# A change to a kernel

A Trainium2 kernel in raw Bass. Each change is traced through the code before it is run; then its result is given, and at the end why.

## The inputs

From the reference program:

~~~python
kernel_name = 'mk_adj_preln_d4_adj_256_5be0ea'
~~~

The reference program's inputs, by name, type and shape:

~~~text
x: float32 [4096, 256]
adj: int32 [4096, 4096]
L0_gnn_W: float32 [256, 256]
L0_gnn_a: float32 [4, 128]
L1_gnn_W: float32 [256, 256]
L1_gnn_a: float32 [512, 1]
L2_gnn_weights: float32 [4, 256, 64]
L2_gnn_biases: float32 [4, 64]
L2_gnn_phis: float32 [4, 128, 1]
L3_gnn_Wq: float32 [256, 256]
L3_gnn_bq: float32 [256]
L3_gnn_Wk: float32 [256, 256]
L3_gnn_bk: float32 [256]
L3_gnn_Wv: float32 [256, 256]
L3_gnn_bv: float32 [256]
~~~

## The kernel

This version passes the check below. Parts that the changes do not touch are left out, as marked.

~~~python
import concourse.bass as bass
from concourse import mybir
from contextlib import ExitStack
F32 = mybir.dt.float32
BF16 = mybir.dt.bfloat16
FP8 = mybir.dt.float8e4
I32 = mybir.dt.int32
I16 = mybir.dt.int16
ALU = mybir.AluOpType
ACT = mybir.ActivationFunctionType
AX = mybir.AxisListType.X
P = 128
N = 4096
D = 256
T = N // P
SLOTS = 24
EPS = 1e-5
GW = D + 8
REACH = 4900.0
DEEP = 5
PAST = 1e30
KS = (23, 14, 13, 12, 12, 11, 11, 10, 10, 10, 9, 9, 9, 9, 8, 8, 8, 8, 8, 7, 7, 7, 7, 6, 6, 6, 6, 5, 5, 5, 4, 3)
DOWN = tuple(range(T))
MIXED = (5, 6, 7, 8, 31, 28, 0, 11, 17, 29, 24, 10, 4, 9, 26, 18, 1, 3, 16, 14, 21, 13, 30, 2, 20, 12, 19, 27, 15, 25, 22, 23)
PAY = 2 * D + 8 + SLOTS
FLOATS = 30100
SPARED = 3
LAST = 14
AHEAD = 28
LATE = 4
SOON = 1 + P * (T - LATE)
EARLY = ((), (6,) * 4, (6,) * 4, (5,) * 4)
class Layer:
    def __init__(self, n, heads, slope, big, order):
        self.n, self.heads, self.slope, self.big, self.order = n, heads, slope, big, order
        self.hd = D // heads
        self.row = (D + 5, D + 2 + SLOTS // 2, D + 8, 2 * D)[n]
        self.slot = max(self.row, D + 8) if n < 3 else self.row
        self.at, self.after = [], []
LAYERS = [Layer(0, 4, 0.2, 1e30, DOWN), Layer(1, 1, 0.01, 9e15, DOWN), Layer(2, 4, 0.2, 1e9, DOWN),
          Layer(3, 4, None, None, MIXED)]
def lay_ring():
    spans, at = [], 0
    for L in LAYERS:
        for t in L.order:
            size = (KS[t] + 1) * L.slot + (D if L.n == 3 else 0)
            at = 0 if at + size > FLOATS else at
            past = [g + 1 for g, (a, b) in enumerate(spans) if a < at + size and b > at]
            L.after.append(max(past + [len(spans) - 7, 0]))
            L.at.append(at)
            spans.append((at, at + size))
            at += size
lay_ring()
def wide(ap, axis, n):
    a = ap.unsqueeze(axis)
    shape = list(a.shape)
    shape[axis] = n
    return a.to_broadcast(shape)
class Steps:
    def __init__(self, sem):
        self.sem, self.n = sem, 0
    def up(self):
        self.n += 1
        return self.n
def weight_loads(L, io, wx, bx, ab):
    out = []
    if L.n == 3:
        for j, w in enumerate("qkv"):
            out.append((wx[:, :, D * j:D * j + D], io["W" + w].rearrange("(k p) n -> p k n", p=P)))
            out.append((bx[0:1, D * j:D * j + D], io["b" + w].unsqueeze(0)))
        return out
    if L.n == 2:
        for k in range(2):
            out.append((wx[:, k, 0:D].rearrange("p (h f) -> p h f", h=4),
                        io["weights"][:, P * k:P * k + P, :].rearrange("h p f -> p h f")))
        out.append((bx[0:1, 0:D], io["biases"].rearrange("h f -> (h f)").unsqueeze(0)))
    else:
        out.append((wx[:, :, 0:D], io[f"W{L.n}"].rearrange("(k p) n -> p k n", p=P)))
    for s in range(2):
        if L.n == 0:
            v = io["a0"][:, 64 * s:64 * s + 64]
        elif L.n == 1:
            v = io["a1"][D * s:D * s + D, :].rearrange("n o -> o n")
        else:
            v = io["phis"][:, 64 * s:64 * s + 64, :].rearrange("h d o -> h (d o)")
        out.append((ab[:, s, :].rearrange("p (h d) -> p h d", h=L.heads), v.partition_broadcast(P)))
    return out
LOADS = (3, 3, 5, 6)
class Dense:
    def __init__(self, nc, ctx, own, io):
        self.io = io
        sem = lambda n: ctx.enter_context(nc.semaphore("g_" + n))
        self.load, self.store, self.made = sem("load"), sem("store"), sem("made")
        self.w_load, self.v_load = sem("w_load"), sem("v_load")
        self.vec, self.act, self.mat = sem("vec"), sem("act"), sem("mat")
        sb = lambda n, s, d=F32: own.enter_context(nc.sbuf_tensor("d_" + n, s, d))
        dr = lambda n, s: nc.dram_tensor("d_" + n, s, F32).ap()
        self.c16 = sb("c", [P, N])
        self.a16 = sb("a", [P, N])
        self.mk = sb("mk", [P, N])
        self.adj = sb("adj", [P, N], I32)
        self.srow = sb("srow", [P, N])
        self.cols = sb("cols", [P, N])
        self.v = sb("v", [P, T, D])
        self.kt = sb("kt", [P, 2, N])
        self.ident = sb("ident", [P, P])
        self.one = sb("one", [1, P])
        self.rowid = sb("rowid", [P, 1])
        self.rows_ = sb("rows", [P, T])
        self.wx = sb("wx", [P, 2, 3 * D])
        self.bx = sb("bx", [1, 3 * D])
        self.ab = sb("ab", [P, 2, D])
        self.x = sb("x", [P, D])
        self.h = sb("h", [P, D])
        self.hT = sb("hT", [P, 2, P])
        self.pr = sb("pr", [P, 3 * D])
        self.qT = sb("qT", [P, 2, P])
        self.y = sb("y", [P, D])
        self.st = sb("st", [P, 16])
        self.s = sb("s", [P, 4])
        self.xd = [io["x"]] + [dr(f"x{n}", [N, D]) for n in range(1, 4)] + [io["out"]]
        self.vd, self.hd = dr("vd", [N, D]), dr("hd", [N, D])
        self.sid, self.sjd = dr("sid", [N, 4]), dr("sjd", [4, N])
        self.qd, self.kd = dr("qd", [P, 2, N]), dr("kd", [P, 2, N])
        self.rd = dr("rd", [P, T])
    def parts(self, L):
        cols = 3 * D if L.n == 3 else D + 2 * L.heads
        return [(0, min(cols, 512), 1)] + ([(512, cols, 2)] if cols > 512 else [])
    def weight_steps(self, L):
        return 0 if L.n == 3 else (8 if L.n == 2 else 4)
    def project_steps(self, L):
        v = 6 + 1 + len(self.parts(L)) + (2 if L.n == 3 else 0)
        p = 1 + len(self.parts(L)) + (2 if L.n == 3 else 0)
        return v, p, {0: 3, 1: 4, 2: 3, 3: 3}[L.n]
    def mask_steps(self, L):
        return 9 if L.n == 3 else (3 if L.n == 2 else 2)
    def head_steps(self, L):
        return (8 if L.n == 3 else 3) + 2 + 8 + 2, (8 if L.n == 3 else 0) + 8 + 1
    def head_loads(self, L):
        return 0 if L.n == 3 else 1
    def attend_steps(self, L):
        v, p = self.head_steps(L)
        return (self.mask_steps(L) + 4 * v * (L.heads // 4) + (v if L.heads == 1 else 0) + self.end_steps(L),
                (8 if L.n == 3 else 0) + L.heads * p, L.heads + (1 if L.n == 0 else 0),
                1 + (1 if L.n in (2, 3) else 0) + (1 if L.n < 3 else 0) + L.heads * self.head_loads(L) + 1
                + (1 if L.n == 1 else 0))
    def end_steps(self, L):
        return {0: 3, 1: 2, 2: 1, 3: 1}[L.n]
    def gpsimd(self, e):
        e.memset(self.ident[:], 0.0).then_inc(self.made)
        e.wait_ge(self.made, 1)
        e.affine_select(out=self.ident[:], in_=self.ident[:], compare_op=ALU.not_equal, fill=1.0, base=0,
                        pattern=[[-1, P]], channel_multiplier=1).then_inc(self.made)
        e.memset(self.one[:], 1.0).then_inc(self.made)
        e.iota(self.rows_[:], [[P, T]], base=0, channel_multiplier=1,
               allow_small_or_imprecise_dtypes=True).then_inc(self.made)
        e.iota(self.cols[:], [[1, N]], base=0, channel_multiplier=0,
               allow_small_or_imprecise_dtypes=True).then_inc(self.made)
    def scalar(self, e):
# ... lines 160 to 165 left out
        for L in LAYERS:
# ... lines 167 to 170 left out
            with e.Fori(0, T) as i:
# ... lines 172 to 180 left out
                else:
                    H = L.heads
# ... lines 183 to 347 left out
    def tensor(self, e):
# ... lines 349 to 352 left out
        for L in LAYERS:
# ... lines 354 to 357 left out
            with e.Fori(0, T) as i:
# ... lines 359 to 363 left out
                for a, b, k in self.parts(L):
                    for c in range(2):
                        m = e.matmul(ps[k][:, 0:b - a], self.hT[:, c, :], self.wx[:, c, a:b], start=(c == 0),
                                     stop=(c == 1 and L.n < 2))
                    if L.n >= 2:
                        m = e.matmul(ps[k][:, 0:b - a], self.one[0:1, :], self.bx[0:1, a:b], start=False, stop=True)
# ... lines 370 to 416 left out
class Sparse:
    def __init__(self, nc, ctx, io, ps):
        self.io, self.ps = io, ps
        sem = lambda n: ctx.enter_context(nc.semaphore("s_" + n))
# ... lines 421 to 447 left out
        dr = lambda n, s, d=F32: nc.dram_tensor("s_" + n, s, d).ap()
# ... lines 449 to 452 left out
        def sb(n, s, d=F32, c=ctx):
            return c.enter_context(nc.sbuf_tensor("s_" + n, s, d))
# ... lines 455 to 492 left out
    def bank(self, b, a=0, n=512):
        return self.ps[:, 512 * b + a:512 * b + a + n]
    def rows(self, L, n):
        t = L.order[n]
        return self.ring[:, L.at[n]:L.at[n] + (KS[t] + 1) * L.slot].rearrange("p (k w) -> p k w", w=L.slot)
    def query(self, n):
        L = LAYERS[3]
        a = L.at[n] + (KS[L.order[n]] + 1) * L.slot
        return self.ring[:, a:a + D]
    def asked_for(self, n):
        return self.bank(4 if n % 2 == 0 else 6, 0, D)
    def total_y(self, n):
        return self.bank(2 + n % 2, 0, D)
    def landed(self, L, n):
        every = lambda M, c: sum(KS[M.order[m]] for m in range(c) if m % 8 == n % 8)
        return 16 * (sum(every(M, T) for M in LAYERS[0:L.n]) + every(L, n + 1))
    def own_landed(self, L, n):
        return 16 * ((4 * L.n + n // 8 + 1) if L.n < 3 else 12 + 2 * (n // 8 + 1))
    def units(self, l, n):
        return 16 + T * (l - 1) + n
    def norms(self, l, n):
        return 8 + T * (l - 1) + n
    def stored(self, l, n):
        return 128 * (l - 1) + (16 if l < 3 else 32) * (n // 4 + 1)
    def scores(self, L, n):
        k, H = KS[L.order[n]] + 1, L.heads
        part = lambda a: a[:, 0:k * H].rearrange("p (k h) -> p k h", h=H)
        return part(self.sc[:, n % 2, :]), part(self.bank(n % 2, 0, 96))
    def project_bank(self, n):
        return 7 if n % 2 == 0 else 5
    def sp_dma(self, e, out, src, sem):
        e.dma_start(out, src, allow_slow_non_contiguous=True).then_inc(sem, 16)
    def sp_weights(self, e, L):
        ab = self.tmp[:, 0, :].rearrange("p (s n) -> p s n", s=2)
        for out, src in weight_loads(L, self.io, self.wx, self.bx, ab):
            self.sp_dma(e, out, src, self.w_in)
    def sp_look(self, e):
# ... lines 530 to 533 left out
        for q in range(32):
            if q % 4 == 2 and q < 30:
                g = q // 4 + 1
                self.sp_dma(e, self.pay[:, 4 * g:4 * g + 4, 0:D], x[:, 4 * g:4 * g + 4, :], self.x_in[g])
# ... lines 538 to 555 left out
    def flag_i(self):
        return self.flag_t[0:1, :]
# ... lines 558 to 573 left out
    def sp_own(self, e, L, n):
# ... lines 575 to 582 left out
        if L.n == 0:
            self.sp_dma(e, g[:, k, 0:D + 8], self.pay_d[rows, D:2 * D + 8], self.own_in[n % 8])
        elif L.n == 3:
            self.sp_dma(e, g[:, k, :], self.tab_d[3][kept, :], self.own_in[n % 8])
            self.sp_dma(e, self.query(n), self.q_d[rows, :], self.own_in[n % 8])
# ... lines 588 to 627 left out
        e.wait_ge(self.made, 9)
        e.affine_select(out=incl[:, P:2 * P], in_=incl[:, 0:P], compare_op=ALU.is_gt, fill=-1.0, base=0,
                        pattern=[[1, P]], channel_multiplier=-1).then_inc(self.made)
        e.memset(self.past[:], 0.0).then_inc(self.made)
        e.wait_ge(self.made, 11)
        e.memset(self.past[0:1, D:D + 4], -PAST).then_inc(self.made)
        e.memset(self.past[0:1, D + 4:D + 5], 0.0).then_inc(self.made)
        e.iota(self.small[:, 0, :], [[P, T]], base=1, channel_multiplier=1,
               allow_small_or_imprecise_dtypes=True).then_inc(self.ruled)
        e.iota(self.ramp[:], [[-1, SLOTS], [0, T]], base=SLOTS, channel_multiplier=0,
               allow_small_or_imprecise_dtypes=True).then_inc(self.ruled)
        e.memset(self.eps[:], EPS).then_inc(self.ruled)
        for room in sorted(set(KS)):
            degrees = [d for d in range(1, SLOTS) if sum(k >= d for k in KS) == sum(k >= room for k in KS)]
            a, b = SLOTS - 1 - degrees[-1], SLOTS - degrees[0]
            e.memset(self.most[:, a:b], float(P * sum(k >= room for k in KS))).then_inc(self.ruled)
    def gp_send(self, e):
        e.wait_ge(self.ranked, 2)
        for t in range(T):
            if t % 4 == 0:
                e.wait_ge(self.picked, t // 4 + 1)
                e.wait_ge(self.tabbed, t + 4)
            e.indirect_dma_start(self.pay_d, bass.IndirectOffsetOnAxis(ap=self.rank_i[:, t:t + 1], axis=0),
                                 self.pay[:, t, :], None).then_inc(self.sent, 16)
    def gp_gather(self, e, L, n, a, b):
        t = L.order[n]
        g = self.rows(L, n)
        early = b < KS[t]
        if L.n == 0:
            e.wait_ge(self.listed, t // 8 + 1)
        if a == 0 and L.after[n]:
            e.wait_ge(self.agg, L.after[n])
        table = self.tab_d[L.n][0:SOON, :] if early else self.tab_d[L.n]
        for k in range(a, b):
            e.indirect_dma_start(g[:, k, 0:L.row], None, table,
                                 bass.IndirectOffsetOnAxis(ap=self.idx[:, t, k:k + 1], axis=0)).then_inc(self.gat[n % 8], 16)
    def gp_home(self, e, n):
        t = LAYERS[3].order[n]
        e.wait_ge(self.x_new, 3 * T + n + 1)
        e.indirect_dma_start(self.io["out"], bass.IndirectOffsetOnAxis(ap=self.home[:, t:t + 1], axis=0),
                             self.xs[:, t, :], None).then_inc(self.out, 16)
    def gp_layer(self, e, L):
        soon = len(EARLY[L.n])
        if L.n == 0:
            e.wait_ge(self.tab0_out, 16 * 5)
            e.wait_ge(self.rank_out, 16)
            e.wait_ge(self.past_out, 16 * 4)
        else:
            for j in range(4):
                e.wait_ge(self.tab_out[j], self.stored(L.n, T - LATE - 4 + j))
            if L.n == 1:
                e.wait_ge(self.lists_out, 16)
            for n in range(soon):
                if L.n == 1:
                    e.wait_ge(self.sorted, n + 1)
                self.gp_gather(e, L, n, 0, EARLY[L.n][n])
            for j in range(4):
                e.wait_ge(self.tab_out[j], self.stored(L.n, T - 4 + j))
            if L.n == 1:
                e.wait_ge(self.sorted, T)
        for n in range(T):
            self.gp_gather(e, L, n, EARLY[L.n][n] if n < soon else 0, KS[L.order[n]])
            if L.n == 3 and n >= 7:
                self.gp_home(e, n - 7)
        if L.n == 3:
            for n in range(T - 7, T):
                self.gp_home(e, n)
            e.wait_ge(self.out, 16 * T)
    def act_look(self, e):
        e.wait_ge(self.made, 3)
        e.activation(self.onesb[:], self.ones[:], ACT.Copy).then_inc(self.copied)
        e.wait_ge(self.shifted_w, 1)
        e.activation(self.bits[:, 0:8], self.bits_i[:].bitcast(F32), ACT.Copy).then_inc(self.copied)
        e.activation(self.bits[:, 8:9], self.ones[:, 0:1], ACT.Copy).then_inc(self.copied)
        e.wait_ge(self.made, 8)
        e.activation(self.wrow[:], self.wrow_f[:].rearrange("p r w -> p (r w)"), ACT.Copy).then_inc(self.copied)
        e.wait_ge(self.made, 10)
        e.activation(self.below[:], self.incl[:].rearrange("p d t -> p (d t)")[:, P:2 * P], ACT.Copy).then_inc(self.copied)
        for q in range(32):
            s, r, m = q // 4, q % 4, q // 2
            e.wait_ge(self.adj_in[r], 16 * (s + 1))
            if q >= 2:
                e.wait_ge(self.piled, q - 1)
            e.activation(self.a8[:, q % 2], self.adj[:, r], ACT.Copy, saturate=False).then_inc(self.conv)
            if r == 0:
                if s:
                    self.act_keys(e, s - 1)
                e.wait_ge(self.var_ok, s + 1)
                e.activation(self.st4[:, 36:40], self.st4[:, 32:36], ACT.Sqrt).then_inc(self.rooted)
                if m:
                    self.act_turned2(e, m - 1)
            elif r == 2:
                if m < LAST:
                    self.act_turned2(e, m - 1)
            else:
                if m and m - 1 < LAST:
                    self.act_rows2(e, m - 1)
                if m < LAST:
                    self.act_hidden2(e, m)
            if q == 19:
                w = self.wx[:, :, GW:GW + 2 * D]
                e.wait_ge(self.gw_in, 64)
                e.activation(w, w, ACT.Square).then_inc(self.squared)
                e.wait_ge(self.normsq, 1)
                e.activation(w[0:1, 0, :], self.bank(5)[0:1, :], ACT.Sqrt, scale=256.0).then_inc(self.rooted_w)
        self.act_keys(e, 7)
        for t in range(0, 2 * LAST, 7):
            self.act_table0(e, t, t + 7)
        for m in range(LAST, T // 2):
            self.act_hidden2(e, m)
            self.act_turned2(e, m)
            self.act_rows2(e, m)
        self.act_table0(e, 2 * LAST, T)
    def act_keys(self, e, s):
        words = self.ps[:, 0:2048].rearrange("p (j n) -> p j n", j=4)[:, :, 0:9 * T].rearrange("p j (r w) -> p j r w", w=9)
        e.wait_ge(self.piled, 4 * s + 4)
        if s >= 2:
            e.wait_ge(self.worded, s - 1)
        e.activation(self.piles[:, s % 2], words[:, :, :, 8], ACT.Copy).then_inc(self.keyed)
        e.activation(self.keys[:, s % 2].rearrange("p j (r w) -> p j r w", w=8), words[:, :, :, 0:8],
                     ACT.Copy).then_inc(self.keyed)
    def act_hidden2(self, e, m):
        st = self.st4
        e.wait_ge(self.normed, m // 2 + 1)
        e.wait_ge(self.turned, m)
        for j in range(2):
            t = 2 * m + j
            e.activation(self.hb[:, j, :], self.pay[:, t, 0:D], ACT.Relu, bias=st[:, 44 + t % 4:45 + t % 4],
                         scale=st[:, 40 + t % 4:41 + t % 4]).then_inc(self.hidden)
    def act_turned2(self, e, m):
        e.wait_ge(self.turned, m + 1)
        e.wait_ge(self.projected, 2 * m)
        e.activation(self.hT[:].rearrange("p j k m -> p (j k m)"), self.bank(6), ACT.Copy).then_inc(self.hT_ok)
    def act_rows2(self, e, m):
        for t in (2 * m, 2 * m + 1):
            e.wait_ge(self.projected, t + 1)
            e.activation(self.pay[:, t, D:2 * D + 8], self.bank(7, 0, D + 8), ACT.Copy).then_inc(self.tabbed)
    def act_table0(self, e, a, b):
        e.wait_ge(self.tabbed, b)
        e.dma_start(self.tab_d[0][0:N, :].rearrange("(t p) d -> p t d", p=P)[:, a:b, 0:D + 4],
                    self.pay[:, a:b, D:2 * D + 4], allow_slow_non_contiguous=True).then_inc(self.tab0_out, 16)
    def act_scale(self, e, l, n):
        st, a = self.stat[:, 16 * (n % 2):16 * (n % 2) + 16], self.as_
        e.wait_ge(self.var_ok, self.norms(l, n) + 1)
        e.activation(st[:, 8:9], st[:, 7:8], ACT.Ln, bias=self.eps[:]).then_inc(self.a)
        e.wait_ge(self.a, a.up())
        e.activation(st[:, 10:11], st[:, 8:9], ACT.Exp, scale=-0.5).then_inc(self.a)
        e.wait_ge(self.a, a.up())
        e.activation(st[:, 11:12], st[:, 12:13], ACT.Copy, scale=st[:, 10:11]).then_inc(self.a)
        e.wait_ge(self.a, a.up())
    def act_hidden(self, e, l, n):
        st = self.stat[:, 16 * (n % 2):16 * (n % 2) + 16]
        self.act_scale(e, l, n)
        if l == 1:
            if n >= 4:
                e.wait_ge(self.tab_out[n % 4], self.stored(1, n - 4))
            h = self.tb[:, n % 4, 0:D]
        else:
            e.wait_ge(self.turned, self.units(l, n) - 1)
            h = self.hb[:, n % 2, :]
        e.activation(h, self.xs[:, n, :], ACT.Relu, bias=st[:, 11:12], scale=st[:, 10:11]).then_inc(self.hidden)
    def act_turned(self, e, l, n):
        j = n % 2
        e.wait_ge(self.turned, self.units(l, n) + 1)
        e.wait_ge(self.projected, T * l + n - 1)
        if l == 3 and n > 1:
            e.wait_ge(self.q_proj, n - 1)
        e.activation(self.hT[:, j].rearrange("p k m -> p (k m)"), self.bank(6, 0, D), ACT.Copy).then_inc(self.hT_ok)
    def act_row(self, e, l, n):
        L = LAYERS[l]
        H = L.heads
        tb, o = self.tb[:, n % 4, :], self.bank(self.project_bank(n))
        rows, kept = slice(P * n, P * n + P), slice(P * n + 1, P * n + P + 1)
        e.wait_ge(self.projected, T * l + n + 1)
        if l > 1:
            e.wait_ge(self.tab_out[n % 4], self.stored(l, n - 4) if n >= 4 else self.stored(l - 1, 28 + n))
        if l == 1:
            e.activation(tb[:, D:D + 2], o[:, D:D + 2], ACT.Copy).then_inc(self.tabbed)
        elif l == 2:
            e.activation(tb[:, 0:D + 2 * H], o[:, 0:D + 2 * H], ACT.Copy).then_inc(self.tabbed)
        else:
            e.wait_ge(self.q_proj, n + 1)
            e.activation(tb[:, 2 * D:3 * D], self.bank(4, 0, D), ACT.Copy, scale=-0.125)
            e.activation(tb[:, 0:2 * D], o, ACT.Copy).then_inc(self.tabbed)
        e.wait_ge(self.tabbed, T * l + n + 1)
        if l < 3:
            e.dma_start(self.tab_d[l][kept, 0:D + 2 * H], tb[:, 0:D + 2 * H],
                        allow_slow_non_contiguous=True).then_inc(self.tab_out[n % 4], 16)
        else:
            e.dma_start(self.tab_d[3][kept, :], tb[:, 0:2 * D],
                        allow_slow_non_contiguous=True).then_inc(self.tab_out[n % 4], 16)
            e.dma_start(self.q_d[rows, :], tb[:, 2 * D:3 * D],
                        allow_slow_non_contiguous=True).then_inc(self.tab_out[n % 4], 16)
    def act_exp(self, e, L, n):
        s, p = self.scores(L, n)
        j = n % 2
        e.wait_ge(self.scored, T * L.n + n + 1)
        for h in range(L.heads):
            m = e.activation(p[:, :, h], s[:, :, h], ACT.Exp, bias=self.least[:, j, h:h + 1], scale=-1.0,
                             accum_out=self.total[:, j, h:h + 1])
        m.then_inc(self.p_ok)
    def act_below(self, e, n):
        em = self.em[:, n % 2, :]
        e.wait_ge(self.agg, n + 1)
        e.activation(em, self.total_y(n), ACT.Relu, scale=-1.0).then_inc(self.ex_in)
        e.wait_ge(self.ex_in, n + 1)
        e.activation(em, em, ACT.Exp, scale=-1.0).then_inc(self.ex_out)
    def act_asked(self, e, n):
        L = LAYERS[3]
        e.wait_ge(self.own_in[n % 8], self.own_landed(L, n))
        if n > 1:
            e.wait_ge(self.scored, 3 * T + n - 1)
        e.activation(self.asked_for(n), self.query(n), ACT.Copy).then_inc(self.asked)
    def act_spare(self, e, n):
        L = LAYERS[3]
        g, p = self.rows(L, n), self.few[:, n % 2]
        e.wait_ge(self.spare_ok, n + 1)
        for k in range(SPARED):
            for h in range(4):
                v = g[:, k, D + 64 * h:D + 64 * h + 64]
                m = e.activation(v, v, ACT.Copy, scale=p[:, k, h:h + 1])
        m.then_inc(self.spared)
    def act_layer(self, e, L):
        l = L.n + 1
        e.preload_act_table_set("natural_log_exp_and_others")
        if l == 1:
            e.wait_ge(self.ruled, 3 + len(set(KS)))
        if l == 4:
            self.act_asked(e, 0)
            self.act_asked(e, 1)
        for n in range(T):
            if l > 1 or n == 0 or n >= AHEAD:
                self.act_exp(e, L, n)
            if l == 1 and n + 1 < AHEAD:
                self.act_exp(e, L, n + 1)
            if l == 4:
                if n + 2 < T:
                    self.act_asked(e, n + 2)
                if n:
                    self.act_spare(e, n - 1)
                continue
            if n and l == 1:
                self.act_below(e, n - 1)
            if n > 1:
                self.act_row(e, l, n - 2)
            if n:
                self.act_hidden(e, l, n - 1)
                self.act_turned(e, l, n - 1)
        if l == 1:
            self.act_below(e, T - 1)
        if l < 4:
            self.act_hidden(e, l, T - 1)
            self.act_row(e, l, T - 2)
            self.act_turned(e, l, T - 1)
            self.act_row(e, l, T - 1)
        else:
            self.act_spare(e, T - 1)
    def vec_weights(self, e, L):
        wx, bx, tmp, vs, H = self.wx, self.bx, self.tmp, self.vs, L.heads
        e.wait_ge(self.w_in, 16 * sum(LOADS[0:L.n + 1]))
        if L.n == 3:
            b = bx[0:1, 0:3 * D]
            e.tensor_copy(self.bs[0:1, :], b).then_inc(self.v)
            e.wait_ge(self.v, vs.up())
            e.tensor_tensor(b, b, self.bs[0:1, :], ALU.subtract).then_inc(self.v)
            e.wait_ge(self.v, vs.up())
            e.tensor_copy(self.bias_part(1), b).then_inc(self.bs_ok)
            e.wait_ge(self.bs_ok, 1)
            e.tensor_tensor(b, b, self.bias_part(1), ALU.subtract).then_inc(self.v)
            e.wait_ge(self.v, vs.up())
            e.tensor_copy(self.bias_part(2), b).then_inc(self.bs_ok)
            return
        ab = tmp[:, 0, :].rearrange("p (s n) -> p s n", s=2)
        prod = tmp[:, 1, :].rearrange("p (k n) -> p k n", k=2)
        for s in (1, 0):
            dst = D + (H if s == 0 else 0)
            e.tensor_tensor(prod, wx[:, :, 0:D], wide(ab[:, s, :], 1, 2), ALU.mult).then_inc(self.v)
            e.wait_ge(self.v, vs.up())
            e.tensor_reduce(wx[:, :, dst:dst + H], prod.rearrange("p k (h d) -> p k h d", h=H), AX,
                            ALU.add).then_inc(self.v)
            e.wait_ge(self.v, vs.up())
            if L.n == 2:
                e.tensor_tensor(prod[0:1, 0, :], bx[0:1, 0:D], ab[0:1, s, :], ALU.mult).then_inc(self.v)
                e.wait_ge(self.v, vs.up())
                e.tensor_reduce(bx[0:1, dst:dst + H], prod[0:1, 0, :].rearrange("p (h d) -> p h d", h=H), AX,
                                ALU.add).then_inc(self.v)
                e.wait_ge(self.v, vs.up())
        e.nop().then_inc(self.w_ok)
    def bias_part(self, n):
        return self.tmp[0:1, n, 0:384].bitcast(BF16)
    def vec_stats(self, e, l, n):
        vs, st = self.vs, self.stat[:, 16 * (n % 2):16 * (n % 2) + 16]
        e.bn_stats(st[:, 0:6], self.xs[:, n, :]).then_inc(self.v)
        e.wait_ge(self.v, vs.up())
        e.wait_ge(self.hidden, T * l + n - 1)
        e.bn_aggr(st[:, 6:8], st[:, 0:6]).then_inc(self.v)
        e.wait_ge(self.v, vs.up())
        e.tensor_scalar(st[:, 12:13], st[:, 6:7], -1.0, None, ALU.mult).then_inc(self.var_ok)
    def vec_look(self, e):
        e.wait_ge(self.made, 7)
        e.tensor_copy(self.bits_i[:], self.bits_f[:]).then_inc(self.v)
        e.wait_ge(self.v, self.vs.up())
        e.tensor_scalar(self.bits_i[:], self.bits_i[:], 23, None, ALU.logical_shift_left).then_inc(self.shifted_w)
        self.vec_weights(e, LAYERS[0])
        for s in range(9):
            if s < 8:
                self.vec_norm4(e, s)
            if s:
                self.vec_words(e, s - 1)
            if s == 7:
                self.vec_degrees(e, 7)
                self.vec_rank(e)
            if s:
                self.vec_decode(e, s - 1)
                self.vec_pick(e, s - 1)
            if s == 5:
                self.vec_bound(e)
        self.vec_decide(e)
    def vec_norm4(self, e, s):
        st, vs = self.st4, self.vs
        mv = st[:, 24:32].rearrange("p (j s) -> p j s", j=4)
        e.wait_ge(self.x_in[s], 16)
        e.wait_ge(self.hidden, 4 * s)
        for j in range(4):
            e.bn_stats(st[:, 6 * j:6 * j + 6], self.pay[:, 4 * s + j, 0:D]).then_inc(self.v)
            vs.up()
        for j in range(4):
            e.wait_ge(self.v, vs.n - 3)
            e.bn_aggr(mv[:, j, :], st[:, 6 * j:6 * j + 6]).then_inc(self.v)
            vs.up()
        e.wait_ge(self.v, vs.n)
        e.tensor_scalar(st[:, 32:36], mv[:, :, 1], EPS, None, ALU.add).then_inc(self.var_ok)
        e.wait_ge(self.rooted, s + 1)
        e.reciprocal(st[:, 40:44], st[:, 36:40]).then_inc(self.v)
        e.wait_ge(self.v, vs.up())
        e.scalar_tensor_tensor(st[:, 44:48], mv[:, :, 0], -1.0, st[:, 40:44], ALU.mult, ALU.mult).then_inc(self.normed)
    def vec_largest(self, e, to, values):
        vs, at = self.vs, [0] * 4
        for step in range(5):
            for j in range(4):
                if step:
                    e.wait_ge(self.v, at[j])
                a = 4 * step
                if step % 2 == 0:
                    e.max(to[:, j, a:a + 8], values[:, j, :]).then_inc(self.v)
                else:
                    e.match_replace(values[:, j, :], to[:, j, a - 4:a + 4], values[:, j, :], 0.0).then_inc(self.v)
                at[j] = vs.up()
        e.wait_ge(self.v, vs.n)
    def vec_degrees(self, e, s):
        e.wait_ge(self.keyed, 2 * s + 1)
        e.tensor_reduce(self.deg[:, 4 * s:4 * s + 4], self.piles[:, s % 2], AX, ALU.add).then_inc(self.v)
        e.wait_ge(self.v, self.vs.up())
    def vec_words(self, e, s):
        e.wait_ge(self.keyed, 2 * s + 2)
        self.vec_largest(e, self.w24, self.keys[:, s % 2])
        if s < 7:
            e.tensor_reduce(self.deg[:, 4 * s:4 * s + 4], self.piles[:, s % 2], AX, ALU.add).then_inc(self.worded)
            if s == 6:
                e.wait_ge(self.worded, 7)
    def vec_rank(self, e):
        vs = self.vs
        flat = lambda a: a.rearrange("p d t -> p (d t)")
        incl, hot, ones = self.incl[:], self.hot[:], SLOTS * T
        every, before = self.ps[:, 0:ones], self.ps[:, 1024:1024 + ones]
        e.wait_ge(self.ruled, 3 + len(set(KS)))
        e.tensor_tensor(hot, self.ramp[:], wide(self.deg[:], 1, SLOTS), ALU.is_equal).then_inc(self.hot_ok)
        e.wait_ge(self.placed, 1)
        e.tensor_tensor_scan(flat(incl), every, flat(hot), 0.0, ALU.add, ALU.max).then_inc(self.v)
        e.wait_ge(self.v, vs.up())
        e.tensor_tensor(self.fits[:], incl[:, 0:SLOTS - 1, T - 1], self.most[:], ALU.is_le).then_inc(self.v)
        e.wait_ge(self.v, vs.up())
        e.tensor_tensor(flat(incl), flat(incl), before, ALU.add).then_inc(self.v)
        e.wait_ge(self.v, vs.up())
        e.tensor_tensor(incl, incl, hot, ALU.mult).then_inc(self.v)
        e.wait_ge(self.v, vs.up())
        e.tensor_reduce(self.rank_f[:], incl.rearrange("p d t -> p t d"), AX, ALU.add).then_inc(self.ranked)
        e.wait_ge(self.ranked, 1)
        e.tensor_copy(self.rank_i[:], self.rank_f[:]).then_inc(self.ranked)
        e.wait_ge(self.ranked, 2)
        e.tensor_scalar(self.rank_f[:], self.rank_f[:], -1.0, float(N), ALU.mult, ALU.add).then_inc(self.ranked)
    def vec_decode(self, e, s):
        vs = self.vs
        K = self.w24[:].rearrange("p j n -> p (j n)")
        wi, wf, base, rest = self.wi[:], self.wf[:], self.base[:], self.rest[:]
        rest3 = rest.rearrange("p (j n) -> p j n", j=4)
        top, exp = self.top, self.exp
        all_ = lambda x: x.rearrange("p j i n -> p (j i n)")
        e.tensor_copy(wi, K).then_inc(self.v)
        e.wait_ge(self.v, vs.up())
        e.tensor_scalar(wi, wi, 255, None, ALU.bitwise_and).then_inc(self.v)
        e.wait_ge(self.v, vs.up())
        e.tensor_copy(wf, wi).then_inc(self.v)
        e.wait_ge(self.v, vs.up())
        e.tensor_scalar(base, wf, 16.0, -134.0, ALU.mult, ALU.add).then_inc(self.v)
        vs.up()
        e.tensor_tensor(rest, K, wf, ALU.subtract).then_inc(self.v)
        e.wait_ge(self.v, vs.up())
        for i in range(DEEP):
            e.tensor_scalar(top[:, :, i, :].bitcast(I32), rest3.bitcast(I32), 0x7F800000, None,
                            ALU.bitwise_and).then_inc(self.v)
            e.wait_ge(self.v, vs.up())
            if i < DEEP - 1:
                e.tensor_tensor(rest3, rest3, top[:, :, i, :], ALU.subtract).then_inc(self.v)
                e.wait_ge(self.v, vs.up())
        e.tensor_scalar(all_(exp[:]), all_(top[:]).bitcast(I32), 23, None, ALU.logical_shift_right).then_inc(self.v)
        e.wait_ge(self.v, vs.up())
        e.tensor_tensor(top[:], exp[:], wide(base.rearrange("p (j n) -> p j n", j=4), 2, DEEP), ALU.add).then_inc(self.v)
        e.wait_ge(self.v, vs.up())
        e.scalar_tensor_tensor(self.cand[:].rearrange("p j c -> p (j c)"), all_(exp[:]), 0.0, all_(top[:]), ALU.is_gt,
                               ALU.mult).then_inc(self.v)
        e.wait_ge(self.v, vs.up())
    def vec_pick(self, e, s):
        vs, sm, of = self.vs, self.small, slice(4 * s, 4 * s + 4)
        lst, flat, to = self.lst[:], self.flat[:], self.pay[:, of, 2 * D + 8:PAY]
        own = sm[:, 0, of]
        self.vec_largest(e, lst, self.cand)
        e.tensor_scalar(flat, lst, 0.0, None, ALU.is_gt).then_inc(self.v)
        e.wait_ge(self.v, vs.up())
        e.tensor_reduce(sm[:, 1, of], flat, AX, ALU.add).then_inc(self.v)
        e.wait_ge(self.v, vs.up())
        e.wait_ge(self.ruled, 1)
        e.tensor_tensor(flat, lst, wide(own, 2, SLOTS), ALU.is_equal).then_inc(self.v)
        e.wait_ge(self.v, vs.up())
        e.tensor_reduce(sm[:, 2, of], flat, AX, ALU.add).then_inc(self.v)
        vs.up()
        e.tensor_copy(to[:, :, SLOTS - 1:SLOTS], own.unsqueeze(2)).then_inc(self.v)
        e.wait_ge(self.v, vs.up())
        e.tensor_tensor(flat, lst, wide(own, 2, SLOTS), ALU.is_gt).then_inc(self.v)
        e.wait_ge(self.v, vs.up())
        e.tensor_tensor(flat, flat, lst, ALU.mult).then_inc(self.v)
        e.wait_ge(self.v, vs.up())
        e.tensor_tensor(to[:, :, 0:SLOTS - 1], flat[:, :, 0:SLOTS - 1], lst[:, :, 1:SLOTS], ALU.max).then_inc(self.picked)
    def vec_bound(self, e):
        vs, w, b = self.vs, self.wx[:, :, GW:GW + 2 * D], self.bx[0:1, GW:GW + 2 * D]
        g = self.stat[0:1, 56:60]
        e.wait_ge(self.rooted_w, 1)
        e.scalar_tensor_tensor(b, b, -1.0, b, ALU.mult, ALU.max).then_inc(self.v)
        e.wait_ge(self.v, vs.up())
        e.tensor_tensor(b, b, w[0:1, 0, :], ALU.add).then_inc(self.v)
        e.wait_ge(self.v, vs.up())
        e.tensor_tensor(b[:, 0:D], b[:, 0:D], b[:, D:2 * D], ALU.mult).then_inc(self.v)
        e.wait_ge(self.v, vs.up())
        e.tensor_reduce(g, b[:, 0:D].rearrange("p (h d) -> p h d", h=4), AX, ALU.add).then_inc(self.v)
        e.wait_ge(self.v, vs.up())
        e.reduce_max(self.stat[0:1, 60:61], g, AX).then_inc(self.v)
        e.wait_ge(self.v, vs.up())
        e.tensor_scalar(self.stat[0:1, 61:62], self.stat[0:1, 60:61], 8.0 * REACH, None, ALU.is_le).then_inc(self.v)
        vs.up()
# ... lines 1077 to 1109 left out
    def vec_scores(self, e, L, n):
        vs, H, k, j = self.vs, L.heads, KS[L.order[n]], n % 2
        s, g = self.scores(L, n)[0], self.rows(L, n)
        mine = g[:, k, D + H:D + 2 * H]
        e.wait_ge(self.own_in[n % 8], self.own_landed(L, n))
        e.wait_ge(self.gat[n % 8], self.landed(L, n))
        e.scalar_tensor_tensor(s, g[:, :, D:D + H], -1.0, wide(mine, 1, k + 1), ALU.mult, ALU.subtract).then_inc(self.v)
        e.wait_ge(self.v, vs.up())
        e.scalar_tensor_tensor(s, s, L.slope, s, ALU.mult, ALU.min).then_inc(self.v)
        e.wait_ge(self.v, vs.up())
        e.tensor_reduce(self.least[:, j, 0:H], s.rearrange("p k h -> p h k"), AX, ALU.min).then_inc(self.scored)
# ... lines 1121 to 1135 left out
    def normals(self, L, n):
        return T * {0: 0, 2: 1, 3: 2}[L.n] + n + 1
    def vec_normal(self, e, L, n):
        vs, H, k, j = self.vs, L.heads, KS[L.order[n]], n % 2
        p, total = self.scores(L, n)[1], self.total[:, j, 0:H]
        e.wait_ge(self.p_ok, T * L.n + n + 1)
        e.reciprocal(total, total).then_inc(self.v)
        e.wait_ge(self.v, vs.up())
        if L.n == 3:
            a = SPARED
            e.tensor_tensor(self.few[:, j], p[:, 0:a], wide(total, 1, a), ALU.mult).then_inc(self.spare_ok)
            e.tensor_tensor(p[:, a:], p[:, a:], wide(total, 1, k + 1 - a), ALU.mult).then_inc(self.normal)
        elif L.n != 1:
            e.tensor_tensor(p, p, wide(total, 1, k + 1), ALU.mult).then_inc(self.normal)
    def vec_places(self, e, n):
# ... lines 1151 to 1174 left out
    def soonest(self, t):
        return max([EARLY[L.n][L.order.index(t)] for L in LAYERS[1:] if L.order.index(t) < len(EARLY[L.n])] + [0])
    def vec_mutual(self, e, n):
        vs = self.vs
        k = KS[n]
        theirs = self.rows(LAYERS[1], n)[:, 0:k, D + 2:D + 2 + SLOTS // 2].bitcast(I16)
        met = self.met[:, 0:k, :]
        e.tensor_scalar(met, theirs, self.vals[:, n, SLOTS - 1:SLOTS], None, ALU.is_equal).then_inc(self.v)
        e.wait_ge(self.v, vs.up())
        e.tensor_reduce(self.hits[:, n, 0:k], met, AX, ALU.add).then_inc(self.v)
        vs.up()
    def sym_i(self):
        return self.missed[0:1, 1:2].bitcast(I32)
# ... lines 1188 to 1204 left out
    def pieces(self, L, n):
        a, b = SPARED if L.n == 3 else 0, KS[L.order[n]] + 1
        c = (a + b + 1) // 2
        return [(a, c), (c, b)] if c < b else [(a, b)]
    def vec_weigh(self, e, L, n):
        H, v0 = L.heads, D if L.n == 3 else 0
        p, parts = self.scores(L, n)[1], self.pieces(L, n)
        if L.n == 1:
            e.wait_ge(self.p_ok, T + n + 1)
        else:
            e.wait_ge(self.normal, self.normals(L, n))
        for a, b in parts:
            g = self.rows(L, n)[:, a:b, v0:v0 + D].rearrange("p k (h d) -> p k h d", h=H)
            e.tensor_tensor(g, g, wide(p[:, a:b], 3, L.hd), ALU.mult).then_inc(self.weighed, 2 // len(parts))
    def vec_finish(self, e, L, n):
        vs, t = self.vs, L.order[n]
        x, y = self.xs[:, t, :], self.total_y(n)
        e.wait_ge(self.agg, T * L.n + n + 1)
        if L.n == 0:
            e.wait_ge(self.xs_in[t // 4], 16)
            e.wait_ge(self.ex_out, n + 1)
            e.scalar_tensor_tensor(x, y, 0.0, x, ALU.max, ALU.add).then_inc(self.v)
            e.wait_ge(self.v, vs.up())
            e.scalar_tensor_tensor(x, self.em[:, n % 2, :], -1.0, x, ALU.add, ALU.add).then_inc(self.x_new)
        elif L.n == 1:
            e.scalar_tensor_tensor(x, y, self.total[:, n % 2, 0:1], x, ALU.mult, ALU.add).then_inc(self.x_new)
        else:
            e.tensor_tensor(x, x, y, ALU.add).then_inc(self.x_new)
        e.wait_ge(self.x_new, T * L.n + n + 1)
    def vec_apart(self, e, n):
        x = self.xs[:, n, :]
        e.wait_ge(self.tabbed, T + n + 1)
        e.tensor_tensor(x, x, self.bank(self.project_bank(n), 0, D), ALU.add).then_inc(self.hw_ok)
    def vec_layer(self, e, L):
        l = L.n + 1
        if L.n == 0:
            self.vec_lists(e)
        if L.n == 1:
            e.wait_ge(self.hw_ok, T)
        if L.n == 2:
            self.vec_symmetric(e)
        if L.n == 3:
            self.vec_last(e, L)
            return
        self.vec_weights(e, LAYERS[l])
        for n in range(T):
            if L.n or n == 0 or n >= AHEAD:
                self.vec_scores(e, L, n)
            if L.n == 0 and (n == 0 or n >= AHEAD):
                self.vec_places(e, n)
            if L.n == 0 and n + 1 < AHEAD:
                self.vec_scores(e, L, n + 1)
                self.vec_places(e, n + 1)
            if L.n == 1:
                self.vec_mutual(e, n)
            if n and (L.n or n >= AHEAD):
                self.vec_finish(e, L, n - 1)
                self.vec_stats(e, l, n - 1)
            self.vec_normal(e, L, n)
            self.vec_weigh(e, L, n)
            if n and L.n == 0 and n < AHEAD:
                self.vec_finish(e, L, n - 1)
                self.vec_stats(e, l, n - 1)
            if L.n == 0 and n > 1:
                self.vec_apart(e, n - 2)
        self.vec_finish(e, L, T - 1)
        self.vec_stats(e, l, T - 1)
        if L.n == 0:
            self.vec_apart(e, T - 2)
            self.vec_apart(e, T - 1)
    def vec_last(self, e, L):
        for n in range(T):
            self.vec_dots(e, n)
            if n:
                self.vec_normal(e, L, n - 1)
                self.vec_weigh(e, L, n - 1)
            if n > 1:
                self.vec_finish(e, L, n - 2)
        self.vec_normal(e, L, T - 1)
        self.vec_weigh(e, L, T - 1)
        self.vec_finish(e, L, T - 2)
        self.vec_finish(e, L, T - 1)
    def pe_look(self, e):
        e.wait_ge(self.copied, 5)
        for q in range(32):
            s, r, m = q // 4, q % 4, q // 2
            e.wait_ge(self.conv, q + 1)
            if r == 0:
                e.wait_ge(self.keyed, 2 * s)
                for j in range(4):
                    e.matmul(self.bank(j, 0, 9 * T), self.onesb[0:1, :], self.wrow[:], start=True, stop=False)
            for b in range(8):
                for j in range(4):
                    a = 9 * (8 * r + b)
                    x = e.matmul(self.bank(j, a, 9), self.a8[:, q % 2, b, P * j:P * j + P], self.bits[:], start=False,
                                 stop=(8 * r + b == T - 1))
            x.then_inc(self.piled)
            if r % 2 and m < LAST:
                self.pe_hidden2(e, m)
            elif r % 2 == 0 and m and m - 1 < LAST:
                self.pe_project2(e, m - 1)
            if q == 19:
                w = self.wx[:, :, GW:GW + 2 * D]
                e.wait_ge(self.squared, 1)
                for c in range(2):
                    x = e.matmul(self.bank(5)[0:1, :], self.ones[:, 0:1], w[:, c, :], start=(c == 0), stop=(c == 1))
                x.then_inc(self.normsq)
        hot = self.hot[:].rearrange("p d t -> p (d t)")
        e.wait_ge(self.keyed, 16)
        e.wait_ge(self.hot_ok, 1)
        for a, b in ((0, 512), (512, SLOTS * T)):
            e.matmul(self.ps[:, a:b], self.onesb[:], hot[:, a:b], start=True, stop=True)
        for a, b in ((0, 512), (512, SLOTS * T)):
            x = e.matmul(self.ps[:, 1024 + a:1024 + b], self.below[:], hot[:, a:b], start=True, stop=True)
        x.then_inc(self.placed)
        for m in range(LAST, T // 2):
            self.pe_hidden2(e, m)
            self.pe_project2(e, m)
        e.wait_ge(self.voted, 1)
        e.matmul(self.bank(4, 0, 1)[0:1, :], self.stat[:, 63:64], self.ones[:, 0:1], start=True,
                 stop=True).then_inc(self.votes)
    def pe_hidden2(self, e, m):
        e.wait_ge(self.hidden, 2 * m + 2)
        e.wait_ge(self.hT_ok, m)
        for j in range(2):
            for k in range(2):
                x = e.transpose(self.bank(6, D * j + P * k, P), self.hb[:, j, P * k:P * k + P], self.ident[:])
        x.then_inc(self.turned)
    def pe_project2(self, e, m):
        cols = D + 8
        e.wait_ge(self.hT_ok, m + 1)
        e.wait_ge(self.w_ok, 1)
        for t in (2 * m, 2 * m + 1):
            e.wait_ge(self.tabbed, t)
            for k in range(2):
                x = e.matmul(self.bank(7, 0, cols), self.hT[:, t % 2, k, :], self.wx[:, k, 0:cols], start=(k == 0),
                             stop=(k == 1))
            x.then_inc(self.projected)
    def pe_hidden(self, e, l, n):
        j = n % 2
        h = self.tb[:, n % 4, 0:D] if l == 1 else self.hb[:, j, :]
        e.wait_ge(self.hidden, T * l + n + 1)
        e.wait_ge(self.hT_ok, self.units(l, n))
        for k in range(2):
            x = e.transpose(self.bank(6, P * k, P), h[:, P * k:P * k + P], self.ident[:])
        x.then_inc(self.turned)
    def pe_project(self, e, l, n):
        j, cols = n % 2, D + 2 * LAYERS[l].heads
        o = self.bank(self.project_bank(n))
        if n == 0:
            if l == 3:
                e.wait_ge(self.bs_in, 32)
            else:
                e.wait_ge(self.w_ok, l + 1)
        e.wait_ge(self.hT_ok, self.units(l, n) + 1)
        e.wait_ge(self.tabbed, max(T, T * l + n - 1))
        if l == 1 and n > 1:
            e.wait_ge(self.hw_ok, n - 1)
        if l == 2 and n == 0:
            e.wait_ge(self.hw_ok, T)
        if l == 3:
            for k in range(2):
                e.matmul(o, self.hT[:, j, k, :], self.wx[:, k, D:3 * D], start=(k == 0), stop=False)
            e.matmul(o, self.onesb[0:3, :], self.bs[:, D:3 * D], start=False, stop=True).then_inc(self.projected)
            q = self.bank(4, 0, D)
            e.wait_ge(self.tabbed, T * l + n)
            for k in range(2):
                e.matmul(q, self.hT[:, j, k, :], self.wx[:, k, 0:D], start=(k == 0), stop=False)
            e.matmul(q, self.onesb[0:3, :], self.bs[:, 0:D], start=False, stop=True).then_inc(self.q_proj)
            return
        for k in range(2):
            x = e.matmul(o[:, 0:cols], self.hT[:, j, k, :], self.wx[:, k, 0:cols], start=(k == 0), stop=(k == 1 and l == 1))
        if l == 2:
            x = e.matmul(o[:, 0:cols], self.ones[0:1, :], self.bx[0:1, 0:cols], start=False, stop=True)
        x.then_inc(self.projected)
    def pe_sum(self, e, L, n):
        g, y, g0 = self.rows(L, n), self.total_y(n), T * L.n + n
        v0, b = D if L.n == 3 else 0, KS[L.order[n]] + 1
        parts = self.pieces(L, n)
        if g0 > 1:
            e.wait_ge(self.x_new, g0 - 1)
        for i, (a, c) in enumerate(parts):
            e.wait_ge(self.weighed, 2 * g0 + (i + 1) * (2 // len(parts)))
            for k in range(a, c):
                x = e.matmul(y, self.ident[:], g[:, k, v0:v0 + D], start=(k == parts[0][0]), stop=(k == b - 1 and L.n < 3))
            if i == 0 and n and L.n in (1, 2):
                self.pe_hidden(e, L.n + 1, n - 1)
        if L.n == 3:
            e.wait_ge(self.spared, n + 1)
            for k in range(SPARED):
                x = e.matmul(y, self.ident[:], g[:, k, v0:v0 + D], start=False, stop=(k == SPARED - 1))
        x.then_inc(self.agg)
    def pe_layer(self, e, L):
        l = L.n + 1
        if L.n == 2:
            e.wait_ge(self.missed_ok, 1)
            e.matmul(self.bank(4, 0, 1)[0:1, :], self.missed[:, 0:1], self.ones[:, 0:1], start=True,
                     stop=True).then_inc(self.met_sum)
            e.wait_ge(self.sym_ok, 1)
        for n in range(T):
            self.pe_sum(e, L, n)
            if n and l == 1:
                self.pe_hidden(e, l, n - 1)
            if n and l < 4:
                self.pe_project(e, l, n - 1)
        if l < 4:
            self.pe_hidden(e, l, T - 1)
            self.pe_project(e, l, T - 1)
def program(nc, x, adj, W0, a0, W1, a1, weights, biases, phis, Wq, bq, Wk, bk, Wv, bv, out):
    io = dict(x=x, adj=adj, W0=W0, a0=a0, W1=W1, a1=a1, weights=weights, biases=biases, phis=phis,
              Wq=Wq, bq=bq, Wk=Wk, bk=bk, Wv=Wv, bv=bv, out=out)
    with ExitStack() as ctx:
        ps = ctx.enter_context(nc.psum_tensor("ps", [P, 4096], F32))
# ... lines 1418 to 1420 left out
        halt = ctx.enter_context(nc.semaphore("halt"))
# ... lines 1422 to 1424 left out
        def chosen(e, sem, flag):
            e.wait_ge(sem, 16)
            return e.value_load(flag, min_val=0, max_val=1)
        @block.sync
        def _(e):
            s.sp_look(e)
            with e.If(chosen(e, s.flag, s.flag_d)):
                for L in LAYERS[0:3]:
                    s.sp_layer(e, L)
                with e.If(chosen(e, s.sym, s.sym_d)):
                    s.sp_layer(e, L3)
# ... lines 1436 to 1508 left out
_INS = ["x", "adj", "L0_gnn_W", "L0_gnn_a", "L1_gnn_W", "L1_gnn_a", "L2_gnn_weights", "L2_gnn_biases", "L2_gnn_phis",
        "L3_gnn_Wq", "L3_gnn_bq", "L3_gnn_Wk", "L3_gnn_bk", "L3_gnn_Wv", "L3_gnn_bv"]
def kernel(**inputs):
# ... lines 1512 to 1517 left out
    for name in _INS:
        a = _np.ascontiguousarray(inputs[name])
        arrays[f"in_{name}_dram"] = a
        args.append(nc.dram_tensor(f"in_{name}_dram", a.shape, _mybir.dt.from_np(a.dtype), kind="ExternalInput").ap())
    args.append(nc.dram_tensor("out_0_dram", (4096, 256), _mybir.dt.float32, kind="ExternalOutput").ap())
# ... lines 1523 to 1526 left out
~~~

## The check

Each version is built for the chip and then run in the instruction-level simulator with its race detector on. The run must end, and the outputs must be finite and agree with the reference within bounds. A version can fail by a data race, a semaphore race, a deadlock, NaN or inf, wrong values, a read of memory that it has not written, or a refusal by the build. The simulator fills memory that was never written with NaN and refuses most reads of bytes that still belong to an earlier tile.

## Change 1, to the kernel above

~~~diff
--- before.py
+++ after.py
@@ -720,7 +720,7 @@
                 if m < LAST:
                     self.act_turned2(e, m - 1)
             else:
-                if m and m - 1 < LAST:
+                if m and m < LAST:
                     self.act_rows2(e, m - 1)
                 if m < LAST:
                     self.act_hidden2(e, m)
@@ -731,6 +731,7 @@
                 e.wait_ge(self.normsq, 1)
                 e.activation(w[0:1, 0, :], self.bank(5)[0:1, :], ACT.Sqrt, scale=256.0).then_inc(self.rooted_w)
         self.act_keys(e, 7)
+        self.act_rows2(e, LAST - 1)
         for t in range(0, 2 * LAST, 7):
             self.act_table0(e, t, t + 7)
         for m in range(LAST, T // 2):
@@ -934,11 +935,12 @@
                 self.vec_norm4(e, s)
             if s:
                 self.vec_words(e, s - 1)
+            if s:
+                self.vec_decode(e, s - 1)
             if s == 7:
                 self.vec_degrees(e, 7)
                 self.vec_rank(e)
             if s:
-                self.vec_decode(e, s - 1)
                 self.vec_pick(e, s - 1)
             if s == 5:
                 self.vec_bound(e)
@@ -1301,7 +1303,7 @@
             x.then_inc(self.piled)
             if r % 2 and m < LAST:
                 self.pe_hidden2(e, m)
-            elif r % 2 == 0 and m and m - 1 < LAST:
+            elif r % 2 == 0 and m and m < LAST:
                 self.pe_project2(e, m - 1)
             if q == 19:
                 w = self.wx[:, :, GW:GW + 2 * D]
@@ -1317,6 +1319,7 @@
         for a, b in ((0, 512), (512, SLOTS * T)):
             x = e.matmul(self.ps[:, 1024 + a:1024 + b], self.below[:], hot[:, a:b], start=True, stop=True)
         x.then_inc(self.placed)
+        self.pe_project2(e, LAST - 1)
         for m in range(LAST, T // 2):
             self.pe_hidden2(e, m)
             self.pe_project2(e, m)
~~~

### Trace

1. Hunks in order.
 - ACT loop, odd `r`: guard of `act_rows2(m - 1)` becomes `m and m < LAST` (bank 7, `pay`, `projected`, `tabbed`).
 - ACT after `act_keys(e, 7)`: adds `act_rows2(e, LAST - 1)`, m = 13.
 - `vec_look`: `vec_decode(s - 1)` moves ahead of `vec_degrees(7)`/`vec_rank` at s = 7 (`w24`, `top`, `exp`, `cand`, semaphore `v`).
 - PE loop, even `r`: guard of `pe_project2(m - 1)` becomes `m and m < LAST` (bank 7, `hT`).
 - PE after `placed`: adds `pe_project2(e, LAST - 1)`.

2. Is every unit still projected and copied once? m = q // 2 runs 0..15. On even q, m = 1..13 projects units 0..12; the new call gives 13; the tail gives 14 and 15. On odd q, m = 1..13 copies 0..12, the new call 13, the tail 14 and 15. `projected` and `tabbed` still end at 32, in the same order of t. The count closes.

3. First trips: at q = 2, PE runs `pe_project2(0)` as before; at q = 3, ACT runs `act_rows2(0)`. At q = 26, m = 13, PE runs unit 12: t = 24 needs `tabbed` 24, from `act_rows2(11)` at ACT q = 25. t = 25 needs `tabbed` 25, from `act_rows2(12)` at ACT q = 27. To reach that, ACT needs `piled` 26 and `conv` goes on; PE has issued `piled` for q = 0..25. No cycle.

4. Can ACT stall at q = 28, where `act_turned2(13)` is unchanged? It waits `turned` 14, from `pe_hidden2(13)` at PE q = 27, and `projected` 26, from units 0..12. Both precede the moved projection. It raises `hT_ok` to 14. At q = 29, 30, 31 ACT only converts, with `piled` up to 30; PE there issues only pile matmuls. ACT reaches `act_keys(7)`: `piled` 32 and `worded` 6 (from `vec_words(5)`), so `keyed` becomes 16.

5. Does PE reach the new call? It waits `keyed` 16, then `hot_ok` 1. VEC at s = 7 needs `hidden` 28 (`act_hidden2(13)` at ACT q = 27), `rooted` 8 and `keyed` 14 (ACT q = 28), then decode(6), which waits only on its own `v`, then `keyed` 15 and `ruled`. None depends on `tabbed` 27 or 28. VEC then waits `placed`, raised before the new PE call. PE runs t = 26 with `hT_ok` 14, `w_ok` 1, `tabbed` 26 (unit 12 copied): `projected` 27. ACT, blocked in `act_rows2(13)`, copies it: `tabbed` 27; PE runs t = 27: `projected` 28, and ACT gives `tabbed` 28. The chain terminates.

6. Bank 7 hazards: the t = 27 matmul overwrites bank 7 only after `wait_ge(self.tabbed, 27)`, and the copy reads only after `projected` t + 1. The preceding PE work writes banks 0 to 3, and VEC's scan reads banks 0 to 3, so `vec_rank` running beside the projection shares no bank with it. The Trainium skill's PSUM page makes bank × quadrant the collision unit. Each group's first matmul has `start=(k == 0)`, in bank 7 alone.

7. Is `hT` still intact when the delayed projection reads it? The next writer is `act_turned2(14)`, which waits `projected` 28. Bank 6 is rewritten by `pe_hidden2(14)` after `hT_ok` 14. `hb` is rewritten by `act_hidden2(14)` after `turned` 14. All three lines close their hazard.

8. After the new ACT call, `act_table0` waits `tabbed` 7, 14, 21, 28; 28 is already assured. ACT then issues `act_hidden2(14)`: `normed` 8 comes from `vec_norm4(7)`. PE's `pe_hidden2(14)` waits `hidden` 30 and gets it. `gp_send` at t = 24 waits `tabbed` 28 and `picked` 7; `picked` 7 comes from pick(6) after rank, as before.

9. VEC reorder: does decode(6) read finished `w24`? `vec_words(6)` ends its largest search with `wait_ge(self.v, vs.n)`, and decode follows directly. The next `w24` write is `vec_words(7)` at s = 8. Counts: `vs` advances at trace time in the same issue order as the increments, and decode ends on `wait_ge(self.v, vs.up())`. `vec_degrees` adds one and waits; rank's `v` steps each wait. Pick then starts with `cand` complete.

10. Can rank destroy decode's result before pick(6) reads `cand`? Rank names `hot`, `incl`, `fits`, `rank_f`, `rank_i`; decode names `wi`, `wf`, `base`, `rest`, `top`, `exp`, `cand`. The names are distinct. The allocations in `__init__` are left out, so sharing cannot be checked; no printed line shows any. At other s the order words, decode, pick is unchanged, and s = 0 and s = 8 get the same guards. `deg[:, 24:28]` is complete by `wait_ge(self.worded, 7)` inside `vec_words(6)`, before rank reads it.

11. Unprinted `sp_look` and `gp_look` waits cannot be traced. Weighing: no printed fault remains. The riskiest new access is PE's delayed read of `hT` and write of bank 7 for t = 26, 27, closed by `e.wait_ge(self.projected, 2 * m)` with m = 14 and `e.wait_ge(self.tabbed, t)`. The remaining doubt is a hidden overlay of `cand` with rank's buffers. The forecast is a pass.

Verdict before the run: it passes the check (chance of passing: 90 in 100).

### Result

The version passed the check. It also gave the right result on a Trainium2 chip.

## Why change 1 passed

A near version deadlocked:

~~~text
DeadlockException: Deadlock detected!
simulate(): machine quiescent with 19 timeline(s) still parked — deadlock:
  core 0 I-133: parked on SemWait { wait: SyncWait { sync_type: semaphore, id: 141, ant_name: Some("s_ranked"), wait_mode: sem_ge_imm, wait_value: Some(3), wait_reg: None }, receive_overhead_ns: 0 }
  core 0 I-16997: parked on SemWait { wait: SyncWait { sync_type: semaphore, id: 170, ant_name: Some("s_hT"), wait_mode: sem_ge_imm, wait_value: Some(13), wait_reg: None }, receive_overhead_ns: 12 }
[cut]
~~~

From that version to this one:

~~~diff
--- before.py
+++ after.py
@@ -26,5 +26,5 @@
 FLOATS = 30100
 SPARED = 3
-LAST = 13
+LAST = 14
 AHEAD = 28
 LATE = 4
@@ -721,5 +721,5 @@
                     self.act_turned2(e, m - 1)
             else:
-                if m and m - 1 < LAST:
+                if m and m < LAST:
                     self.act_rows2(e, m - 1)
                 if m < LAST:
@@ -732,11 +732,12 @@
                 e.activation(w[0:1, 0, :], self.bank(5)[0:1, :], ACT.Sqrt, scale=256.0).then_inc(self.rooted_w)
         self.act_keys(e, 7)
-        for t in range(0, 24, 6):
-            self.act_table0(e, t, t + 6)
+        self.act_rows2(e, LAST - 1)
+        for t in range(0, 2 * LAST, 7):
+            self.act_table0(e, t, t + 7)
         for m in range(LAST, T // 2):
             self.act_hidden2(e, m)
             self.act_turned2(e, m)
             self.act_rows2(e, m)
-        self.act_table0(e, 24, T)
+        self.act_table0(e, 2 * LAST, T)
     def act_keys(self, e, s):
         words = self.ps[:, 0:2048].rearrange("p (j n) -> p j n", j=4)[:, :, 0:9 * T].rearrange("p j (r w) -> p j r w", w=9)
@@ -1303,5 +1304,5 @@
             if r % 2 and m < LAST:
                 self.pe_hidden2(e, m)
-            elif r % 2 == 0 and m and m - 1 < LAST:
+            elif r % 2 == 0 and m and m < LAST:
                 self.pe_project2(e, m - 1)
             if q == 19:
@@ -1319,4 +1320,5 @@
             x = e.matmul(self.ps[:, 1024 + a:1024 + b], self.below[:], hot[:, a:b], start=True, stop=True)
         x.then_inc(self.placed)
+        self.pe_project2(e, LAST - 1)
         for m in range(LAST, T // 2):
             self.pe_hidden2(e, m)
~~~

The easiest place to break is the hand-over round `LAST`: ACT's `act_turned2(m - 1)` must run for each unit whose projection PE issues inside the loop.

With `LAST = 14`, at q = 26 (r = 2, m = 13) the test `if m < LAST` holds. So `act_turned2(12)` brings `hT_ok` to 13, and PE's `pe_project2(12)` at q = 26, kept in the loop by `m < LAST`, meets `wait_ge(self.hT_ok, m + 1)`. At q = 28 `act_turned2(13)`, guarded by `if m:` and not by `LAST`, finds `turned` 14 from `pe_hidden2(13)`, issued at q = 27.

The near version has `LAST = 13`. At q = 26 ACT skips `act_turned2(12)`, yet PE's guard `m - 1 < LAST` (12 < 13) still calls `pe_project2(12)`, which needs `hT_ok` 13. The message shows a park on `s_hT` at 13; the instruction is likely that one. ACT's old guard also runs `act_rows2(12)` at q = 27, which waits for `projected` 25, so neither engine moves. The park on `s_ranked` at 3 is likely a consequence.

The rule comes from the code: the increment a wait needs must be issued before its own queue blocks on that wait's result. The kernel before the change already had `LAST = 14`, which protected the old guards.

The trace in hindsight. Step 4, with step 5, decided it: `turned` 14 and `projected` 26 precede the moved projection, and nothing before `placed` needs `tabbed` 27.

Step 3: "PE has issued `piled` for q = 0..25" is short by one; `x.then_inc(self.piled)` for q = 26 precedes `pe_project2(12)`, giving 27. Step 6: "VEC's scan reads banks 0 to 3" is wrong; the scan reads `every`, columns 0 to 767, banks 0 and 1, and the later add reads `before` in banks 2 and 3. Neither alters the finding.

Step 10 rested on allocations left out of `__init__`, and step 11 on unseen `sp_look` and `gp_look` waits. The simulator pass and the correct chip result show no fault from them in those runs.

To carry over. When a split point such as `LAST` or a guard on it moves between two engines, list at the boundary trips which unit each engine handles, and check that the increment for every wait is issued before its own queue can block on that wait's result.
